# A change to a kernel

A Trainium2 kernel in raw Bass. Each change is traced through the code before it is run; then its result is given, and at the end why.

## The inputs

From the reference program:

~~~python
kernel_name = 'mk_cond_seq_d2_seqx_r2_78c132'
~~~

The reference program's inputs, by name, type and shape:

~~~text
x: float32 [4, 1024, 512]
cond_1024: float32 [4, 512]
L0_cond_ada_w: float32 [512, 3072]
L0_cond_ada_b: float32 [3072]
L0_cond_ssm_w1: float32 [512, 512]
L0_cond_ssm_b1: float32 [512]
L0_cond_ssm_w2: float32 [512, 512]
L0_cond_ssm_b2: float32 [512]
L0_cond_ff_w1: float32 [512, 1024]
L0_cond_ff_b1: float32 [1024]
L0_cond_ff_w2: float32 [1024, 512]
L0_cond_ff_b2: float32 [512]
L1_cond_ln_g: float32 [512]
L1_cond_ln_b: float32 [512]
L1_cond_Wg: float32 [512, 512]
L1_cond_bg: float32 [512]
L1_cond_Wb: float32 [512, 512]
L1_cond_bb: float32 [512]
L1_cond_Wqkv: float32 [1536, 512]
L1_cond_bqkv: float32 [1536]
L1_cond_Wp: float32 [512, 512]
L1_cond_bp: float32 [512]
L1_cond_W1: float32 [2048, 512]
L1_cond_b1: float32 [2048]
L1_cond_W2: float32 [512, 2048]
L1_cond_b2: float32 [512]
~~~

## The kernel

This version passes the check below. Parts that the changes do not touch are left out, as marked.

~~~python
from contextlib import ExitStack
import concourse.bass as bass
from concourse import mybir
P = 128
B, N, D = 4, 1024, 512
T = B * N
FF = 2 * D
H, HD = 16, 32
KT = D // P
FT = FF // P
CH = 512
NCH = T // CH
TT = CH // P
# ... lines 14 to 29 left out
HI, LO = 0, 1
TERMS = ((HI, HI), (HI, LO), (LO, HI))
# ... lines 32 to 35 left out
        last = pe.matmul(out, stationary(a), moving(b), start=start and n == 0, stop=stop and n == len(TERMS) - 1)
# ... lines 37 to 41 left out
def setup_stage(nc, sh, cond_t, ada_w, wg_t, wb_t, row_bias, lngb, colpack, neg_mask, ident_in, weights):
    with ExitStack() as ctx:
        def sb(name, shape, dt=F32):
            return ctx.enter_context(nc.sbuf_tensor(name, shape, dt))
        def sem(name):
            return ctx.enter_context(nc.semaphore(name))
# ... lines 48 to 59 left out
        raw_loaded = [sem(f"su_raw_loaded{i}") for i in range(2)]
        silu_ready = sem("su_silu_ready")
        row_ps_ready = sem("su_row_ps_ready")
        rows_ready = sem("su_rows_ready")
        gb_step = sem("su_gb_step")
        turned_ready = sem("su_turned_ready")
        mod_ready = sem("su_mod_ready")
        w_hi = sem("su_w_hi")
        w_lo = sem("su_w_lo")
        br_step = sem("su_br_step")
        rows_stored = sem("su_rows_stored")
        ps = sh.ps
        n_weights = len(weights)
        def raw_view(n):
            return raw_w[:, n % 2, :].rearrange("p (k n) -> p k n", n=weights[n].shape[-1])
        block = ctx.enter_context(nc.Block())
        @block.sync
        def _(sp):
            sp.dma_start(cond[:], cond_t).then_inc(consts_loaded, 16)
            sp.dma_start(bias4[:], row_bias.partition_broadcast(B)).then_inc(consts_loaded, 16)
            sp.dma_start(lngb4[:], lngb.partition_broadcast(B)).then_inc(consts_loaded, 16)
            sp.dma_start(sh.cols[:], colpack).then_inc(consts_loaded, 16)
            sp.dma_start(br_raw[:], sh.biasrows_in[0:2, :].partition_broadcast(2)).then_inc(consts_loaded, 16)
            sp.dma_start(sh.mask2[:], neg_mask).then_inc(consts_loaded, 16)
            sp.dma_start(sh.ident[:], ident_in).then_inc(consts_loaded, 16)
            for n in range(8):
                if n >= RING:
                    sp.wait_ge(row_ps_ready, n - RING + 1)
                src = ada_w[:, n * D:(n + 1) * D] if n < 6 else (wg_t if n == 6 else wb_t)
                sp.dma_start(mod_w[:, n % RING], src.rearrange("(k p) n -> p k n", p=P)).then_inc(mod_w_loaded[n % RING], 16)
        @block.scalar
        def _(act):
            for n in range(2):
                act.dma_start(raw_view(n), weights[n]).then_inc(raw_loaded[n], 16)
            act.wait_ge(consts_loaded, 7 * 16)
            nc.scalar.activation(silu[:], cond[:], ACT.Silu).then_inc(silu_ready, 1)
            for n in range(n_weights):
                act.wait_ge(raw_loaded[n % 2], 16 * (n // 2 + 1))
                nc.scalar.copy(sh.w0[:, HI, n, :], raw_w[:, n % 2, :]).then_inc(w_hi, 1)
                if n >= 1 and n + 1 < n_weights:
                    act.wait_ge(w_lo, n)
                    act.dma_start(raw_view(n + 1), weights[n + 1]).then_inc(raw_loaded[(n + 1) % 2], 16)
        @block.tensor
        def _(pe):
            pe.wait_ge(silu_ready, 1)
            for n in range(8):
                pe.wait_ge(mod_w_loaded[n % RING], 16 * (n // RING + 1))
                act_t = silu if n < 6 else cond
                for k in range(KT):
                    last = pe.matmul(ps[n][0:B, :], act_t[:, k, :], mod_w[:, n % RING, k, :], start=k == 0, stop=k == KT - 1)
                last.then_inc(row_ps_ready, 1)
            pe.wait_ge(rows_ready, 8)
            pe.wait_ge(gb_step, 3)
            for i, row in enumerate(TURNED):
                for k in range(KT):
                    at = (i * KT + k) * B
                    last = pe.transpose(ps[0][:, at:at + B], rows[:, row, k * P:(k + 1) * P], sh.ident[0:B, 0:B])
            last.then_inc(turned_ready, 1)
        @block.vector
        def _(dve):
            nc.vector.memset(sh.ones2[:].bitcast(F32), 1.0)
            nc.vector.memset(sh.ones_col[:], 1.0)
            dve.wait_ge(consts_loaded, 7 * 16)
            nc.vector.tensor_copy(br_hi[:], br_raw[:]).then_inc(br_step, 1)
            dve.wait_ge(br_step, 1)
            nc.vector.scalar_tensor_tensor(sh.bias_rows[:], br_hi[:].bitcast(F32), sh.mask2[:, 0:1], br_raw[:], ALU.mult, ALU.add).then_inc(br_step, 1)
            for n in range(n_weights):
                dve.wait_ge(w_hi, n + 1)
                nc.vector.tensor_tensor(sh.w0[:, LO, n, :], raw_w[:, n % 2, :], sh.w0[:, HI, n, :].bitcast(F32), ALU.subtract).then_inc(w_lo, 1)
            for n in range(8):
                dve.wait_ge(row_ps_ready, n + 1)
                one = 1.0 if n in (SCALE_MSA, SCALE_MLP) else 0.0
                nc.vector.scalar_tensor_tensor(rows[:, n, :], ps[n][0:B, :], one, bias4[:, n, :], ALU.add, ALU.add).then_inc(rows_ready, 1)
            dve.wait_ge(rows_ready, 8)
            nc.vector.tensor_tensor(rows[:, SLN_S, :], rows[:, GAMMA, :], lngb4[:, 0, :], ALU.mult).then_inc(gb_step, 1)
            nc.vector.tensor_tensor(rows[:, SLN_T, :], rows[:, GAMMA, :], lngb4[:, 1, :], ALU.mult).then_inc(gb_step, 1)
            dve.wait_ge(gb_step, 2)
            nc.vector.tensor_tensor(rows[:, SLN_T, :], rows[:, SLN_T, :], rows[:, BETA, :], ALU.add).then_inc(gb_step, 1)
            dve.wait_ge(turned_ready, 1)
            nc.vector.tensor_copy(sh.mod[:].rearrange("p a k b -> p (a k b)"), ps[0][:, 0:len(TURNED) * KT * B]).then_inc(mod_ready, 1)
# ... lines 140 to 146 stand in the diff
            for i, row in enumerate(SPREAD):
                pool.dma_start(sh.rows_d[i], rows[:, row, :]).then_inc(rows_stored, 16)
            pool.wait_ge(rows_stored, 16 * len(SPREAD))
            pool.wait_ge(mod_ready, 1)
def l0_stage(nc, sh, x_in):
    with ExitStack() as ctx:
        def sb(name, shape, dt=F32):
            return ctx.enter_context(nc.sbuf_tensor(name, shape, dt))
        def sem(name):
            return ctx.enter_context(nc.semaphore(name))
        x = sb("l0_x", [P, TT, D])
        x1 = sb("l0_x1", [P, 2, TT, D])
        xn = sb("l0_xn", [P, TT, D])
        nt = sb("l0_nt", [P, 2, KT, CH], F32R)
        ht = sb("l0_ht", [P, 2, KT, CH], F32R)
        hf = sb("l0_hf", [P, 2, FT, CH], F32R)
        gt = sb("l0_gt", [P, 2, CH])
        gate = sb("l0_gate", [P, 2, D])
        stats = sb("l0_stats", [P, 2, TT, 6])
        mv = sb("l0_mv", [P, 2, TT, 2])
        ve = sb("l0_ve", [P, 2, TT])
        rstd = sb("l0_rstd", [P, 2, TT])
        x_loaded = sem("l0_x_loaded")
        gate_loaded = [sem("l0_gate_msa_loaded"), sem("l0_gate_mlp_loaded")]
        xn_ready = [sem("l0_xn1_ready"), sem("l0_xn2_ready")]
        turned = [sem("l0_t1_done"), sem("l0_t2_done")]
        turned_taken = [sem("l0_t1_taken"), sem("l0_t2_taken")]
        gt_full = sem("l0_gt_full")
        gt_hi = sem("l0_gt_hi")
        gt_lo = sem("l0_gt_lo")
        l1_done = sem("l0_l1_done")
        l2_done = sem("l0_l2_done")
        f1_done = sem("l0_f1_done")
        f2_done = sem("l0_f2_done")
        gated = [sem("l0_l2_gated"), sem("l0_f2_gated")]
        x1_ready = sem("l0_x1_ready")
        x2_ready = sem("l0_x2_ready")
        x1_free = sem("l0_x1_free")
        stats_ready = [sem("l0_stats1_ready"), sem("l0_stats2_ready")]
        mv_ready = [sem("l0_mv1_ready"), sem("l0_mv2_ready")]
        ve_ready = [sem("l0_ve1_ready"), sem("l0_ve2_ready")]
        rstd_ready = [sem("l0_rstd1_ready"), sem("l0_rstd2_ready")]
        ps = sh.ps
        w1 = [sh.w0[:, a, 0, :].rearrange("p (k n) -> p k n", k=KT) for a in (HI, LO)]
        w2 = [sh.w0[:, a, 1, :].rearrange("p (k n) -> p k n", k=KT) for a in (HI, LO)]
        fw1 = [sh.w0[:, a, 2:4, :].rearrange("p a (k n) -> p (a k) n", n=FF) for a in (HI, LO)]
        fw2 = [sh.w0[:, a, 4:6, :].rearrange("p a (k n) -> p (a k) n", n=D) for a in (HI, LO)]
        x_v = x_in.rearrange("(s t p) d -> s p t d", s=NCH, p=P)
        x2_v = sh.x2_d.rearrange("(s t p) d -> s p t d", s=NCH, p=P)
        PER = 4 + KT + KT + FT
        U_L1, U_T2, U_T1, U_F1 = 0, 4, 8, 12
        def uses(s, at):
            return at - U_T1 if s is None else KT + PER * s + at
        def before(s):
            return None if isinstance(s, int) and s == 0 else s - 1
        def banks(parity, flip):
            lo = 4 * ((parity + flip) % 2)
            return ps[lo:lo + 4]
        block = ctx.enter_context(nc.Block())
        @block.sync
        def _(sp):
            def load_x(s):
                sp.dma_start(x[:], x_v[s]).then_inc(x_loaded, 16)
            def load_gate(which, b):
                sp.dma_start(gate[:, which, :], sh.rows_d[which, b].partition_broadcast(P)).then_inc(gate_loaded[which], 16)
            def step(s, parity, b_next, first, last):
                if not last:
                    sp.wait_ge(x1_ready, TT * (s + 1))
                    load_x(s + 1)
                    if parity == 1:
                        load_gate(0, b_next)
                if not first:
                    store(s - 1, 1 - parity)
                    if parity == 0 and not last:
                        load_gate(1, b_next)
            def store(s, slot):
                sp.wait_ge(x2_ready, TT * (s + 1))
                sp.dma_start(x2_v[s], x1[:, slot]).then_inc(x1_free, 16)
            load_x(0)
            load_gate(0, 0)
# ... lines 227 to 231 left out
            step(NCH - 1, 1, None, False, True)
            store(NCH - 1, 1)
            sp.wait_ge(x1_free, 16 * (NCH + 2))
        @block.tensor
        def _(pe):
# ... lines 237 to 299 left out
            step(NCH - 1, 1, False, True)
            second_ff(NCH - 1, banks(0, 0), U_F1 - KT)
        @block.scalar
        def _(act):
            def slot_free(u):
                return [] if isinstance(u, int) and u < 2 else [(gt_hi, u - 1), (gt_lo, u - 1)]
# ... lines 306 to 330 left out
            step(NCH - 1, 1, B - 1, None, True)
        @block.vector
        def _(dve):
            def hi_parts(u0, n, dst):
                for i in range(n):
                    dve.wait_ge(gt_full, u0 + i + 1)
                    nc.vector.tensor_copy(dst[:, HI, i, :], gt[:, i % 2, :]).then_inc(gt_hi, 1)
            def ln_stats(which, s, src):
                for t in range(TT):
                    nc.vector.bn_stats(stats[:, which, t, :], src[:, t, :]).then_inc(stats_ready[which], 1)
                for t in range(TT):
                    wait_apart(dve, sh.dve_passed, [(stats_ready[which], TT * s + t + 1)])
                    nc.vector.bn_aggr(mv[:, which, t, :], stats[:, which, t, :]).then_inc(mv_ready[which], 1)
            def ln_apply(which, s, src, other_turned):
                dve.wait_ge(rstd_ready[which], s + 1)
                for t in range(TT):
                    if other_turned is not None:
                        dve.wait_ge(turned[1 - which], TT * other_turned + t + 1)
                    nc.vector.tensor_scalar(xn[:, t, :], src[:, t, :], mv[:, which, t, 0:1], rstd[:, which, t:t + 1],
                                            ALU.subtract, ALU.mult).then_inc(xn_ready[which], 1)
            def residual(which, s, half, src, dst, done, ready):
                for t in range(TT):
                    dve.wait_ge(done, TT * s + t + 1)
                    nc.vector.tensor_tensor(half[t][:], half[t][:], gate[:, which, :], ALU.mult).then_inc(gated[which], 1)
# ... lines 355 to 359 left out
            def step(s, parity, b, b_prev, first, last):
                lo, hi = banks(parity, 0), banks(parity, 1)
                hi_parts(uses(s, U_L1), KT, ht)
# ... lines 363 to 375 left out
                hi_parts(uses(s, U_T2), KT, ht)
                if not last:
                    hi_parts(uses(s, U_T1), KT, nt)
                hi_parts(uses(s, U_F1 - (KT if last else 0)), FT, hf)
# ... lines 380 to 383 left out
            hi_parts(uses(None, U_T1), KT, nt)
# ... lines 385 to 388 left out
            step(NCH - 1, 1, B - 1, B - 1, False, True)
            second_residual(NCH - 1, 1, banks(0, 0), B - 1)
        @block.gpsimd
        def _(pool):
            def lo_parts(u0, n, dst):
                for i in range(n):
                    pool.wait_ge(gt_hi, u0 + i + 1)
                    nc.gpsimd.tensor_tensor(dst[:, LO, i, :], gt[:, i % 2, :], dst[:, HI, i, :].bitcast(F32),
                                            ALU.subtract).then_inc(gt_lo, 1)
            def inv_std(which, s):
                pool.wait_ge(mv_ready[which], TT * (s + 1))
                nc.gpsimd.tensor_tensor(ve[:, which, :], mv[:, which, :, 1], sh.eps[:, 0], ALU.add).then_inc(ve_ready[which], 1)
                pool.wait_ge(ve_ready[which], s + 1)
# ... lines 402 to 417 left out
            step(NCH - 1, True)
def qkv_stage(nc, sh, wqkv):
    with ExitStack() as ctx:
        def sb(name, shape, dt=F32):
            return ctx.enter_context(nc.sbuf_tensor(name, shape, dt))
        def sem(name):
            return ctx.enter_context(nc.semaphore(name))
# ... lines 425 to 437 left out
        mv = sb("qk_mv", [P, TT, 2])
# ... lines 439 to 446 left out
        stats_ready, mv_ready = sem("qk_stats_ready"), sem("qk_mv_ready")
        ve_ready, rstd_ready = sem("qk_ve_ready"), sem("qk_rstd_ready")
# ... lines 449 to 457 left out
        x_v = sh.x2_d.rearrange("(s t p) d -> s p t d", s=NCH, p=P)
        block = ctx.enter_context(nc.Block())
        @block.sync
        def _(sp):
# ... lines 462 to 478 left out
            sp.wait_ge(qk_free, 16 * NM * (NCH + 1))
        @block.tensor
        def _(pe):
# ... lines 482 to 489 left out
            def step(s, parity, last):
                pe.wait_ge(gt_hi, KT * (s + 1))
                pe.wait_ge(gt_lo, KT * (s + 1))
                for m in range(NM):
                    if m >= KT and not (isinstance(s, int) and s == 0):
# ... lines 495 to 516 left out
            step(NCH - 1, 1, True)
        @block.scalar
        def _(act):
            def styled(s, b):
                for k in range(KT):
                    waits = [(turned, TT * (s + 1))]
                    if not (isinstance(s, int) and s == 0 and k < 2):
# ... lines 524 to 528 left out
            def step(s, b, b_next, half):
                for m in range(NM):
                    act.wait_ge(qk_done, NM * s + m + 1)
                    act.wait_ge(qk_free, 16 * NM * (s + 1))
                    nc.scalar.activation(qk[:, m, HI, :], ps[m][:], ACT.Identity,
# ... lines 534 to 548 left out
            for c in range(3):
                act.wait_ge(raw_loaded[c], 16)
                nc.scalar.copy(w[:, HI, c], raw[:, c]).then_inc(w_hi, 1)
# ... lines 552 to 556 left out
            step(NCH - 1, B - 1, None, 1)
            act.wait_ge(v_free, 16 * TT * (NCH + 1))
        @block.vector
        def _(dve):
            def norm(s, slot, loads):
# ... lines 562 to 564 left out
                for t in range(TT):
                    wait_apart(dve, sh.dve_passed, [(stats_ready, TT * s + t + 1)])
                    nc.vector.bn_aggr(mv[:, t, :], stats[:, t, :]).then_inc(mv_ready, 1)
                dve.wait_ge(rstd_ready, s + 1)
                for t in range(TT):
                    if not (isinstance(s, int) and s == 0):
                        dve.wait_ge(turned, TT * (s - 1) + t + 1)
                    nc.vector.tensor_scalar(xn[:, t, :], x[:, slot, t, :], mv[:, t, 0:1], rstd[:, t:t + 1],
                                            ALU.subtract, ALU.mult).then_inc(xn_ready, 1)
            def hi_parts(s, parity):
                for k in range(KT):
                    dve.wait_ge(gt_full, KT * s + k + 1)
                    nc.vector.tensor_copy(nt[:, parity, HI, k, :], gt[:, k % 2, :]).then_inc(gt_hi, 1)
            def step(s, parity, loads):
                if loads is not None:
                    norm(s + 1, 1 - parity, loads)
                for m in range(NM):
                    dve.wait_ge(qk_hi, NM * s + m + 1)
                    nc.vector.scalar_tensor_tensor(qk[:, m, LO, :], ps[m][:], sh.cols[:, C_BQ + m:C_BQ + m + 1],
                                                   qk[:, m, HI, :].bitcast(F32), ALU.add, ALU.subtract).then_inc(qk_lo, 1)
                if loads is not None:
                    hi_parts(s + 1, 1 - parity)
# ... lines 587 to 592 left out
            nc.vector.scalar_tensor_tensor(bv[:], bv_hi[:].bitcast(F32), sh.mask2[:, 0:1], bv_raw[:], ALU.mult, ALU.add).then_inc(bv_step, 1)
            for c in range(3):
                dve.wait_ge(w_hi, c + 1)
                nc.vector.tensor_tensor(w[:, LO, c], raw[:, c], w[:, HI, c].bitcast(F32), ALU.subtract).then_inc(w_lo, 1)
            hi_parts(0, 0)
# ... lines 598 to 601 left out
            step(NCH - 1, 1, None)
        @block.gpsimd
        def _(pool):
            def inv_std(s):
                pool.wait_ge(mv_ready, TT * (s + 1))
                nc.gpsimd.tensor_tensor(ve[:], mv[:, :, 1], sh.eps[:, 1], ALU.add).then_inc(ve_ready, 1)
                pool.wait_ge(ve_ready, s + 1)
                nc.gpsimd.tensor_tensor(rstd[:], ve[:], sh.minus_half[:], ALU.pow).then_inc(rstd_ready, 1)
            def lo_parts(s, parity):
                for k in range(KT):
                    pool.wait_ge(gt_hi, KT * s + k + 1)
                    nc.gpsimd.tensor_tensor(nt[:, parity, LO, k, :], gt[:, k % 2, :],
                                            nt[:, parity, HI, k, :].bitcast(F32), ALU.subtract).then_inc(gt_lo, 1)
# ... lines 615 to 623 left out
def attention_stage(nc, sh, wp_t):
    with ExitStack() as ctx:
        def sb(name, shape, dt=F32):
            return ctx.enter_context(nc.sbuf_tensor(name, shape, dt))
        def sem(name):
            return ctx.enter_context(nc.semaphore(name))
# ... lines 630 to 692 left out
        def _(sp):
            def load_stack(g, slot):
                for row, part in enumerate((HI, LO, HI)):
                    src = sh.qk_d[1, part, g].rearrange("(j d) n -> d j n", d=HD)
                    sp.dma_start(ks[HD * row:HD * (row + 1), slot].bitcast(F32), src).then_inc(stack_loaded[slot], 16)
                for half in range(QH):
                    for row, part in enumerate((HI, HI, LO)):
# ... lines 700 to 707 left out
            def store(g, half):
                sp.wait_ge(out_ready, halves(g, half))
                sp.dma_start(sh.at_d[g, :, half * CH:(half + 1) * CH], out[:, half]).then_inc(out_free[half], 16)
            def group(g, slot, nth=None, first=False, load=True, with_next=True):
# ... lines 712 to 715 left out
                if not first:
                    store(g - 1, 0)
                if with_next:
                    place_neg(g + 1, (slot + 1) % RING, 0)
                if not first:
                    store(g - 1, 1)
# ... lines 722 to 725 left out
            for half in range(QH):
                store(G - 1, half)
# ... lines 728 to 730 left out
        def _(pe):
            def max_unit(unit, keys):
                g, slot, half, u, n = unit
                j, c = u // TT, u % TT
                if keys == 0 and not (isinstance(n, int) and n < 2):
# ... lines 736 to 738 left out
            def turn_neg(g, half):
                pe.wait_ge(neg_ready, 2 * halves(g, half))
                if not (isinstance(g, int) and g == 0):
                    pe.wait_ge(den_taken, halves(g, half) - 2)
                pe.transpose(den_ps[0:2 * UNITS, 0:P], neg[:].rearrange("p a n -> p (a n)"), sh.ident[:]).then_inc(negt_done, 1)
            def energies(g, slot, i, j):
                if not (isinstance(g, int) and HG * (STEPS * g + i) + j < 2):
# ... lines 746 to 748 left out
            def av(g, slot, i):
                kc = i % KC
                pe.wait_ge(exp_done, HG * (STEPS * g + i + 1))
                if kc == 0 and not (isinstance(g, int) and g == 0 and i == 0):
# ... lines 753 to 758 left out
            def den(g, pair, turned=None):
                pe.wait_ge(pair_ready, PAIRS * g + pair + 1)
                n = pair % (KC // 2)
                if n == 0 and not (isinstance(g, int) and g == 0 and pair == 0):
# ... lines 763 to 818 left out
        def _(act):
            def take_neg(g, half):
                act.wait_ge(negt_done, halves(g, half))
                if not (isinstance(g, int) and g == 0 and half == 0):
                    act.wait_ge(negm_loaded, 32 * (halves(g, half) - 1))
                nc.scalar.copy(neg_t[:], den_ps[0:2 * UNITS, 0:P]).then_inc(negt_taken, 1)
            def take_av(g, half):
                act.wait_ge(av_done, STEPS * g + KC * (half + 1))
                if not (isinstance(g, int) and g == 0):
                    act.wait_ge(out_ready, halves(g, half) - 2)
                nc.scalar.activation(av_sb[:, half], av_ps[:], ACT.Copy, scale=SOFTMAX_SCALE).then_inc(av_taken, 1)
            def take_den(g, half):
                act.wait_ge(den_done, KC // 2 * halves(g, half))
                if not (isinstance(g, int) and g == 0):
# ... lines 833 to 857 left out
            nc.scalar.copy(sh.wp[:, HI], wp_raw[:]).then_inc(wp_split, 1)
# ... lines 859 to 863 left out
        def _(dve):
# ... lines 865 to 867 left out
            def negate_max(g, half):
                dve.wait_ge(max_done, UNITS * halves(g, half))
                if not (isinstance(g, int) and g == 0 and half == 0):
                    dve.wait_ge(negt_done, halves(g, half) - 1)
                nc.vector.tensor_scalar(neg[:, HI, :].bitcast(F32R), mrow[:, half], -1.0, None, ALU.mult).then_inc(neg_ready, 1)
                dve.wait_ge(neg_ready, 2 * halves(g, half) - 1)
                nc.vector.scalar_tensor_tensor(neg[:, LO, :], mrow[:, half], -1.0, neg[:, HI, :], ALU.mult, ALU.subtract).then_inc(neg_ready, 1)
            def invert(g, half, piece):
                if piece == 0:
                    dve.wait_ge(den_taken, halves(g, half))
                    if not (isinstance(g, int) and g == 0):
                        dve.wait_ge(out_ready, halves(g, half) - 2)
                cols = slice(piece * PC, (piece + 1) * PC)
                nc.vector.reciprocal(rden[:, half, cols], den_sb[:, half, cols]).then_inc(rden_ready, 1)
            def group(g, slot, nth=None, first=False, load=True, with_next=True):
                for i in range(STEPS):
                    units = units_of_step(g, slot, i, with_next)
                    for unit in units[0:1]:
                        take_max(*unit)
                    if i >= 12:
                        invert(g, 0, i - 12)
                    elif not first:
                        invert(g - 1, *((1, i - 4) if i >= 4 else (0, i + 4)))
                    for unit in units[1:2]:
                        take_max(*unit)
                    if i == TURN[1] - 1:
                        negate_max(g, 1)
                    if with_next and i == TURN[0] - 1:
                        negate_max(g + 1, 0)
            nc.vector.memset(ks[96:98].bitcast(F32), 1.0).then_inc(ones_ready, 1)
            nc.vector.memset(rden[:], 1.0).then_inc(out_free[0], 16)
            nc.vector.memset(den_sb[:], 1.0).then_inc(out_free[1], 16)
            for n in range(FIRST_UNITS):
                take_max(0, 0, n // UNITS, n % UNITS, n)
                if n == UNITS - 1:
                    negate_max(0, 0)
            dve.wait_ge(bp_loaded, 16)
            nc.vector.tensor_copy(bp_hi[:], bp_raw[:]).then_inc(bp_step, 1)
            dve.wait_ge(bp_step, 1)
            nc.vector.scalar_tensor_tensor(sh.bp[:], bp_hi[:].bitcast(F32), sh.mask2[:, 0:1], bp_raw[:], ALU.mult, ALU.add)
            groups(dve, group)
            for piece in range(4, PIECES):
                invert(G - 1, 0, piece)
            for piece in range(PIECES):
                invert(G - 1, 1, piece)
        @block.gpsimd
        def _(pool):
            def finish(g, half):
                pool.wait_ge(av_taken, halves(g, half))
                pool.wait_ge(rden_ready, PIECES * halves(g, half))
                pool.wait_ge(out_free[half], 16 * (g + 1))
                nc.gpsimd.tensor_tensor(out[:, half], av_sb[:, half], rden[:, half], ALU.mult).then_inc(out_ready, 1)
            def group(g, slot, nth=None, first=False, load=True, with_next=True):
                for pair in range(PAIRS):
                    if pair in (1, 5) and not first:
                        finish(g - 1, pair // 4)
                    pool.wait_ge(exp_done, HG * (STEPS * g + 2 * pair + 2))
                    if not (first and pair < 2):
                        pool.wait_ge(den_done, PAIRS * g + pair - 1)
                    a = 2 * pair % 4
                    nc.gpsimd.tensor_tensor(psum2[:, pair % 2], probs[:, a], probs[:, a + 1], ALU.add).then_inc(pair_ready, 1)
            pool.wait_ge(wp_split, 1)
            nc.gpsimd.tensor_tensor(sh.wp[:, LO], wp_raw[:], sh.wp[:, HI].bitcast(F32), ALU.subtract)
            groups(pool, group)
            for half in range(QH):
                finish(G - 1, half)
def out_stage(nc, sh, y_out):
    with ExitStack() as ctx:
        def sb(name, shape, dt=F32):
            return ctx.enter_context(nc.sbuf_tensor(name, shape, dt))
        def sem(name):
            return ctx.enter_context(nc.semaphore(name))
        a_f = sb("o_a", [P, 2, KT, CH])
        a_s = sb("o_as", [P, 2, 2, KT, CH], F32R)
        x = sb("o_x", [P, 2, TT, D])
        h1 = sb("o_h1", [P, 2, TT, D])
        z = sb("o_z", [P, 2, TT, D])
        st = sb("o_st", [P, 2, 2, D])
        stats = sb("o_stats", [P, TT, 6])
        mv = sb("o_mv", [P, TT, 2])
        ve = sb("o_ve", [P, TT])
        rstd = sb("o_rstd", [P, TT])
        neg_mean = sb("o_neg_mean", [P, TT])
        shift = sb("o_shift", [P, TT])
# ... lines 952 to 962 stand in the diff
        z_free = [sem("o_z_free0"), sem("o_z_free1")]
        ps = sh.ps
        x_v = sh.x2_d.rearrange("(s t p) d -> s p t d", s=NCH, p=P)
        y_v = y_out.rearrange("(s t p) d -> s p t d", s=NCH, p=P)
        def chunks(eng, chunk):
            for half in range(2):
                chunk(half, 0, half, first=True)
            with eng.Fori(1, B - 1) as b:
                for half in range(2):
                    chunk(2 * b + half, b, half)
            for half in range(2):
                chunk(2 * (B - 1) + half, B - 1, half, last=True)
        block = ctx.enter_context(nc.Block())
        @block.sync
        def _(sp):
            def load_a(b, half):
                for k in range(KT):
                    sp.dma_start(a_f[:, half, k], sh.at_d[KT * b + k, :, half * CH:(half + 1) * CH]).then_inc(a_loaded[half], 16)
            def load_x(b, half):
                sp.dma_start(x[:, half], x_v[2 * b + half]).then_inc(x_loaded[half], 16)
            def load_st(b, half):
                for i in range(2):
# ... lines 985 to 991 stand in the diff
                sp.wait_ge(y_ready, TT * (s + 1))
                sp.dma_start(y_v[s], z[:, half]).then_inc(z_free[half], 16)
                if not last:
                    load_st(b + 1, half)
            for half in range(2):
                load_a(0, half)
                load_x(0, half)
                load_st(0, half)
            chunks(sp, chunk)
            for half in range(2):
                sp.wait_ge(z_free[half], 16 * (B + 1))
        @block.tensor
        def _(pe):
            def chunk(s, b, half, first=False, last=False):
# ... lines 1006 to 1012 stand in the diff
                    for k in range(KT):
                        ins = split_product(pe, acc[:], lambda a: a_s[:, half, a, k, t * P:(t + 1) * P],
                                            lambda a: sh.wp[:, a, k, :], False, k == KT - 1)
                    ins.then_inc(p_done, 1)
            chunks(pe, chunk)
        @block.scalar
        def _(act):
            def hi_parts(s, b, half, first):
                act.wait_ge(a_loaded[half], 16 * KT * (b + 1))
                if not first:
                    act.wait_ge(p_done, TT * (s - 1))
# ... lines 1024 to 1036 stand in the diff
        @block.vector
        def _(dve):
            def scale(s, half, t):
                dve.wait_ge(z_norm, TT * s + t + 1)
                nc.vector.tensor_tensor(z[:, half, t, :], z[:, half, t, :], st[:, half, 0, :], ALU.mult).then_inc(z_scaled, 1)
            def finish(s, half):
                for t in range(TT):
                    dve.wait_ge(z_scaled, TT * s + t + 1)
                    dve.wait_ge(h1t_ready, TT * s + t + 1)
                    nc.vector.tensor_tensor(z[:, half, t, :], z[:, half, t, :], h1[:, half, t, :], ALU.add).then_inc(y_ready, 1)
            def chunk(s, b, half, first=False, last=False):
                dve.wait_ge(x_loaded[half], 16 * (b + 1))
                alone = isinstance(s, int) and s == 0
                if not alone:
                    dve.wait_ge(st_loaded[1 - half], 32 * (b + half))
                if not first:
                    dve.wait_ge(y_ready, TT * (s - 1))
                for t in range(TT):
                    dve.wait_ge(p_done, TT * s + t + 1)
                    nc.vector.tensor_tensor(h1[:, half, t, :], ps[4 * half + t][:], x[:, half, t, :], ALU.add).then_inc(h1_ready, 1)
                    if not alone:
                        scale(s - 1, 1 - half, t)
                    dve.wait_ge(h1_ready, TT * s + t + 1)
                    nc.vector.bn_stats(stats[:, t, :], h1[:, half, t, :]).then_inc(stats_ready, 1)
# ... lines 1061 to 1070 stand in the diff
                scale(NCH - 1, 1, t)
            finish(NCH - 1, 1)
# ... lines 1073 to 1079 stand in the diff
            def chunk(s, b, half, first=False, last=False):
                pool.wait_ge(mv_ready, TT * (s + 1))
# ... lines 1082 to 1091 stand in the diff
                pool.wait_ge(st_loaded[half], 32 * (b + 1))
                for t in range(TT):
                    pool.wait_ge(z_norm, TT * s + t + 1)
                    nc.gpsimd.tensor_tensor(h1[:, half, t, :], h1[:, half, t, :], st[:, half, 1, :], ALU.add).then_inc(h1t_ready, 1)
            for half in range(2):
                lo_parts(half, half)
            chunks(pool, chunk)
def build(nc, x, cond_t, ada_w, wg_t, wb_t, row_bias, lngb, colpack, biasrows, neg_mask, ident, w1, w2, fw1, fw2, wqkv, wp_t, y,
          stages=5):
    with ExitStack() as ctx:
        sh = Shared()
        def sb(name, shape, dt=F32):
            return ctx.enter_context(nc.sbuf_tensor(name, shape, dt))
        sh.psum = ctx.enter_context(nc.psum_tensor("banks", [P, 8, CH], F32))
        sh.ps = [sh.psum[:, i] for i in range(8)]
        sh.ident = sb("ident_sb", [P, P])
        sh.cols = sb("cols", [P, NCOL])
        sh.mod = sb("mod", [P, len(TURNED), KT, B])
        sh.ones2 = sb("ones2", [2, P], F32R)
# ... lines 1111 to 1117 stand in the diff
        sh.rows_d = nc.dram_tensor("rows_scratch", [len(SPREAD), B, D], F32, kind="Internal").ap()
        sh.x2_d = nc.dram_tensor("x2_scratch", [T, D], F32, kind="Internal").ap()
        sh.qk_d = nc.dram_tensor("qk_scratch", [2, 2, G, P, N], F32, kind="Internal").ap()
        sh.v_d = nc.dram_tensor("v_scratch", [G, P, KC, P], F32, kind="Internal").ap()
        sh.at_d = nc.dram_tensor("attn_scratch", [G, P, N], F32, kind="Internal").ap()
        weights = [w1.rearrange("(k p) n -> p k n", p=P), w2.rearrange("(k p) n -> p k n", p=P)]
        weights += [fw1[256 * i:256 * (i + 1)].rearrange("(k p) n -> p k n", p=P) for i in range(2)]
        weights += [fw2[512 * i:512 * (i + 1)].rearrange("(k p) n -> p k n", p=P) for i in range(2)]
        with ExitStack() as l0:
            sh.w0 = l0.enter_context(nc.sbuf_tensor("l0_weights", [P, 2, 6, 2048], F32R))
            sh.bias_rows = l0.enter_context(nc.sbuf_tensor("bias_rows", [2, 2, D], F32R))
            setup_stage(nc, sh, cond_t, ada_w, wg_t, wb_t, row_bias, lngb, colpack, neg_mask, ident, weights)
            if stages >= 2:
                l0_stage(nc, sh, x)
        if stages >= 3:
            qkv_stage(nc, sh, wqkv)
        sh.wp = sb("wp", [P, 2, KT, D], F32R)
        sh.bp = sb("bp", [2, D], F32R)
        if stages >= 4:
            attention_stage(nc, sh, wp_t)
        if stages >= 5:
            out_stage(nc, sh, y)
def layout(i):
    import numpy as np
    a = {k: np.asarray(v) for k, v in i.items()}
    f = "L0_cond_", "L1_cond_"
    cols = lambda v: v.reshape(-1, P).T
    by_kind = a[f[1] + "Wqkv"].reshape(D, 3, D)
    b_kind = a[f[1] + "bqkv"].reshape(D, 3)
    out = {
        "x": a["x"].reshape(T, D),
        "cond_t": a["cond_1024"].T.reshape(KT, P, B).transpose(1, 0, 2),
        "ada_w": a[f[0] + "ada_w"],
        "wg_t": a[f[1] + "Wg"].T,
        "wb_t": a[f[1] + "Wb"].T,
        "row_bias": np.concatenate([a[f[0] + "ada_b"].reshape(6, D), a[f[1] + "bg"][None], a[f[1] + "bb"][None]]),
        "lngb": np.stack([a[f[1] + "ln_g"], a[f[1] + "ln_b"]]),
        "colpack": np.concatenate([cols(a[f[0] + "ssm_b1"]), cols(a[f[0] + "ff_b1"]), cols(b_kind[:, 0]), cols(b_kind[:, 1])], 1),
        "biasrows": np.stack([a[f[0] + "ssm_b2"], a[f[0] + "ff_b2"], b_kind[:, 2], a[f[1] + "bp"]]),
        "neg_mask": np.array([[0.0], [-1.0]], np.float32),
        "ident": np.eye(P, dtype=np.float32),
        "w1": a[f[0] + "ssm_w1"],
        "w2": a[f[0] + "ssm_w2"],
        "fw1": a[f[0] + "ff_w1"],
        "fw2": a[f[0] + "ff_w2"],
        "wqkv": by_kind.transpose(1, 2, 0),
        "wp_t": a[f[1] + "Wp"].T,
    }
    return {k: np.ascontiguousarray(v) for k, v in out.items()}
def kernel(**inputs):
    import concourse.bacc as bacc
    from concourse.bass_utils import run_bass_kernel_spmd
    nc = bacc.Bacc("TRN2", target_bir_lowering=False, num_devices=1)
    arrays = layout(inputs)
    args = {k: nc.dram_tensor(k, v.shape, mybir.dt.from_np(v.dtype), kind="ExternalInput").ap() for k, v in arrays.items()}
    y = nc.dram_tensor("y", (T, D), F32, kind="ExternalOutput").ap()
    build(nc, y=y, **args)
    got = run_bass_kernel_spmd(nc, [arrays], core_ids=[0])
    return got.results[0]["y"].reshape(B, N, D)
~~~

## The check

Each version is built for the chip and then run in the instruction-level simulator with its race detector on. The run must end, and the outputs must be finite and agree with the reference within bounds. A version can fail by a data race, a semaphore race, a deadlock, NaN or inf, wrong values, a read of memory that it has not written, or a refusal by the build. The simulator fills memory that was never written with NaN and refuses most reads of bytes that still belong to an earlier tile.

## Change 1, to the kernel above

~~~diff
--- before.py
+++ after.py
@@ -140,7 +140,6 @@
         @block.gpsimd
         def _(pool):
             nc.gpsimd.memset(sh.minus_half[:], -0.5)
-            nc.gpsimd.memset(sh.minus_one[:], -1.0)
             nc.gpsimd.memset(sh.eps[:, 0], L0_EPS)
             nc.gpsimd.memset(sh.eps[:, 1], L1_EPS)
             pool.wait_ge(gb_step, 3)
@@ -952,11 +951,12 @@
         a_loaded = [sem("o_a_loaded0"), sem("o_a_loaded1")]
         x_loaded = [sem("o_x_loaded0"), sem("o_x_loaded1")]
         st_loaded = [sem("o_st_loaded0"), sem("o_st_loaded1")]
-        a_hi, a_lo = sem("o_a_hi"), sem("o_a_lo")
+        a_hi, a_lo, a_lo_last = sem("o_a_hi"), sem("o_a_lo"), sem("o_a_lo_last")
         p_done = sem("o_p_done")
         h1_ready = sem("o_h1_ready")
         stats_ready, mv_ready = sem("o_stats_ready"), sem("o_mv_ready")
         ve_ready, rstd_ready, shift_ready = sem("o_ve_ready"), sem("o_rstd_ready"), sem("o_shift_ready")
+        neg_mean_ready = sem("o_neg_mean_ready")
         z_norm, z_scaled = sem("o_z_norm"), sem("o_z_scaled")
         h1t_ready = sem("o_h1t_ready")
         y_ready = sem("o_y_ready")
@@ -985,7 +985,8 @@
                     sp.dma_start(st[:, half, i], sh.rows_d[2 + i, b].partition_broadcast(P)).then_inc(st_loaded[half], 16)
             def chunk(s, b, half, first=False, last=False):
                 if not last:
-                    sp.wait_ge(a_lo, KT * (s + 1))
+                    sp.wait_ge(a_lo, (KT - 1) * (s + 1))
+                    sp.wait_ge(a_lo_last, s + 1)
                     load_a(b + 1, half)
                     sp.wait_ge(h1_ready, TT * (s + 1))
                     load_x(b + 1, half)
@@ -1006,7 +1007,8 @@
                 if not first:
                     pe.wait_ge(h1_ready, TT * (s - 1))
                 pe.wait_ge(a_hi, KT * (s + 1))
-                pe.wait_ge(a_lo, KT * (s + 1))
+                pe.wait_ge(a_lo, (KT - 1) * (s + 1))
+                pe.wait_ge(a_lo_last, s + 1)
                 for t in range(TT):
                     acc = ps[4 * half + t]
                     pe.matmul(acc[:], sh.ones2[:], sh.bp[:], start=True, stop=False)
@@ -1024,13 +1026,13 @@
                 for k in range(KT):
                     nc.scalar.copy(a_s[:, half, HI, k], a_f[:, half, k]).then_inc(a_hi, 1)
             def chunk(s, b, half, first=False, last=False):
+                if not last:
+                    hi_parts(s + 2, b + 1, half, False)
                 act.wait_ge(shift_ready, s + 1)
                 act.wait_ge(z_free[half], 16 * (b + 1))
                 for t in range(TT):
                     nc.scalar.activation(z[:, half, t, :], h1[:, half, t, :], ACT.Identity,
                                          bias=shift[:, t:t + 1], scale=rstd[:, t:t + 1]).then_inc(z_norm, 1)
-                if not last:
-                    hi_parts(s + 2, b + 1, half, False)
             for half in range(2):
                 hi_parts(half, 0, half, True)
             chunks(act, chunk)
@@ -1061,10 +1063,23 @@
                 for t in range(TT):
                     wait_apart(dve, sh.dve_passed, [(stats_ready, TT * s + t + 1)])
                     nc.vector.bn_aggr(mv[:, t, :], stats[:, t, :]).then_inc(mv_ready, 1)
+                dve.wait_ge(mv_ready, TT * (s + 1))
+                if not alone:
+                    dve.wait_ge(shift_ready, s)
+                nc.vector.tensor_scalar(neg_mean[:], mv[:, :, 0], -1.0, None, ALU.mult).then_inc(neg_mean_ready, 1)
+                if not last:
+                    lo_part(s + 2, half)
                 if not alone:
                     finish(s - 1, 1 - half)
+            def lo_part(s, half):
+                k = KT - 1
+                dve.wait_ge(a_hi, KT * (s + 1))
+                nc.vector.tensor_tensor(a_s[:, half, LO, k], a_f[:, half, k], a_s[:, half, HI, k].bitcast(F32),
+                                        ALU.subtract).then_inc(a_lo_last, 1)
             nc.vector.memset(rstd[:], 0.0).then_inc(z_free[0], 16)
             nc.vector.memset(ve[:], 0.0).then_inc(z_free[1], 16)
+            for half in range(2):
+                lo_part(half, half)
             chunks(dve, chunk)
             dve.wait_ge(st_loaded[1], 32 * B)
             for t in range(TT):
@@ -1073,7 +1088,7 @@
         @block.gpsimd
         def _(pool):
             def lo_parts(s, half):
-                for k in range(KT):
+                for k in range(KT - 1):
                     pool.wait_ge(a_hi, KT * s + k + 1)
                     nc.gpsimd.tensor_tensor(a_s[:, half, LO, k], a_f[:, half, k], a_s[:, half, HI, k].bitcast(F32),
                                             ALU.subtract).then_inc(a_lo, 1)
@@ -1082,10 +1097,10 @@
                 if not (isinstance(s, int) and s == 0):
                     pool.wait_ge(z_norm, TT * s)
                 nc.gpsimd.tensor_tensor(ve[:], mv[:, :, 1], sh.eps[:, 1], ALU.add).then_inc(ve_ready, 1)
-                nc.gpsimd.tensor_tensor(neg_mean[:], mv[:, :, 0], sh.minus_one[:], ALU.mult).then_inc(ve_ready, 1)
-                pool.wait_ge(ve_ready, 2 * (s + 1))
+                pool.wait_ge(ve_ready, s + 1)
                 nc.gpsimd.tensor_tensor(rstd[:], ve[:], sh.minus_half[:], ALU.pow).then_inc(rstd_ready, 1)
                 pool.wait_ge(rstd_ready, s + 1)
+                pool.wait_ge(neg_mean_ready, s + 1)
                 nc.gpsimd.tensor_tensor(shift[:], neg_mean[:], rstd[:], ALU.mult).then_inc(shift_ready, 1)
                 if not last:
                     lo_parts(s + 2, half)
@@ -1111,7 +1126,6 @@
         sh.ones_col = sb("ones_col", [P, HD])
         sh.mask2 = sb("mask2", [2, 1])
         sh.minus_half = sb("minus_half", [P, TT])
-        sh.minus_one = sb("minus_one", [P, TT])
         sh.eps = sb("eps", [P, 2, TT])
         sh.act_passed, sh.dve_passed, sh.pe_passed = (ctx.enter_context(nc.semaphore(f"{e}_passed")) for e in ("act", "dve", "pe"))
         sh.biasrows_in = biasrows
~~~

### Trace

1. The diff in order:
 - Setup, Pool: the memset of `sh.minus_one` goes.
 - `out_stage` semaphores: `a_lo_last` and `neg_mean_ready` are added.
 - SP chunk: `a_lo` threshold becomes `(KT - 1) * (s + 1)`, plus `a_lo_last >= s + 1`, before `load_a(b + 1, half)` into `a_f[:, half]`.
 - PE chunk: the same two waits replace one.
 - ACT chunk: `hi_parts(s + 2, ...)` moves from after the `z` activations to the front.
 - DVE chunk: `neg_mean` is computed, then `lo_part(s + 2, half)` writes `a_s[:, half, LO, 3]`, then comes the old `finish(s - 1, ...)`. Two `lo_part` calls precede the chunks.
 - Pool: `lo_parts` covers k = 0..2; `ve_ready` counts one per chunk; there is a wait on `neg_mean_ready`.
 - Build: the `sh.minus_one` allocation goes.

2. `sh.minus_one`: the printed readers were only the removed Pool multiply. Lines 402 to 417 of `l0_stage` and a few others are left out, so another use there cannot be judged. No printed line names it after the change. The removed tensor is 16 bytes per partition.

3. Counts, with KT = 4, TT = 4, NCH = 8. Per chunk Pool adds 3 to `a_lo` and DVE adds 1 to `a_lo_last`. For s = 0 the thresholds are 3 and 1; for s = 3, 12 and 4; for s = 7, 24 and 8. Both producers issue in chunk order and each semaphore has one producing engine. The pair says that all four LO parts of chunk s are written. Each LO part waited on `a_hi`, so `a_f[:, half]` has been read by ACT, Pool and DVE before `load_a` overwrites it. The counts agree.

4. New DVE operands: `a_s[:, half, LO, k]` is SBUF F32R, and the inputs are two SBUF tensors starting at partition 0, the same form that DVE already uses on `w0` in setup. `tensor_scalar(neg_mean[:], mv[:, :, 0], -1.0, ...)` is a plain SBUF operation over `[P, 4]`. Both are legal by the printed forms.

5. `neg_mean`: does DVE overwrite it while Pool still reads the previous value? DVE waits `shift_ready >= s` when s > 0, and Pool's read of chunk s - 1 is the instruction that raises that count to s. The read of `mv` follows `dve.wait_ge(mv_ready, TT * (s + 1))`. Pool reads `neg_mean` after `neg_mean_ready >= s + 1`. For `ve`, `ve_ready >= s + 1` with one increment per chunk covers the write before the pow. Ordered both ways.

6. Does DVE's LO write race PE's reads of the same half? `lo_part(s + 2)` waits `a_hi >= KT * (s + 3)`. ACT raises that only after `act.wait_ge(p_done, TT * ((s + 2) - 1))`, which is TT * (s + 1), so PE has finished chunk s on this half. The same wait protects ACT's earlier HI writes. No race.

7. Start-up, before the chunks: SP loads `a` for b = 0, both halves, so each `a_loaded` gets 16 * 4 = 64. ACT does `hi_parts(0)` and `hi_parts(1)`, bringing `a_hi` to 8. DVE's `lo_part(0, 0)` waits 4 and `lo_part(1, 1)` waits 8; `a_lo_last` = 2. Pool brings `a_lo` to 6. PE can run chunks 0 and 1. This part progresses.

8. Chunk 0. SP passes `a_lo >= 3` and `a_lo_last >= 1`, issues `load_a(1, 0)`, which takes `a_loaded[0]` to 128, waits `h1_ready >= 4`, issues `load_x(1, 0)`, and then stands at `sp.wait_ge(y_ready, TT * (s + 1))`, that is 4. ACT's `hi_parts(2, 1, 0, False)` needs `a_loaded[0] >= 128` and `p_done >= 4`; both come, so `a_hi` = 12. DVE computes h1, statistics and `neg_mean`, and `lo_part(2, 0)` passes at `a_hi >= 12`. As s = 0 is `alone`, there is no `finish`. Pool raises `shift_ready` to 1, and ACT normalises z for chunk 0, `z_norm` = 4. Chunk 0 completes on DVE and ACT, while SP is held at `y_ready >= 4`.

9. Who raises `y_ready` to 4? Only `finish(0, 0)`, which DVE calls at the end of its chunk 1. In the changed order chunk 1 (b = 0, half = 1, `last` false) first executes `lo_part(s + 2, half)` = `lo_part(3, 1)`, whose wait is `dve.wait_ge(a_hi, KT * (s + 1))` with s = 3, that is 16.

10. Who raises `a_hi` from 12 to 16? ACT's `hi_parts(3, 1, 1, False)`, now at the front of ACT chunk 1. It starts with `act.wait_ge(a_loaded[half], 16 * KT * (b + 1))`, with b = 1 and half = 1: `a_loaded[1] >= 128`. That semaphore stands at 64 from the initial `load_a(0, 1)`.

11. Who adds the other 64? `load_a(1, 1)`, issued only in SP chunk 1. `chunks` runs chunk 0 to its end first, and SP chunk 0 is at `y_ready >= 4`. Lines 985 to 991 in the diff run straight into this wait, so no unseen line intervenes. The circle is: SP chunk 0 waits for `finish(0, 0)` on DVE; DVE stands before it in `lo_part(3, 1)` waiting `a_hi >= 16`; ACT waits `a_loaded[1] >= 128`; SP must issue that load after the store it is held on.

12. Can another path free it? Could `a_hi` reach 16 by another increment? Only `hi_parts` increments it, four per call, and three calls have run. Could `y_ready` rise elsewhere? Only `finish` touches it. The old order had DVE call `finish(0, 0)` with no wait on chunk 3's `a_hi`, so SP went on. The Trainium skill (debugging hangs page) lists an unsatisfiable set of semaphore waits as a usual kernel-level hang; this is one.

13. Other places: ACT standing in `hi_parts(3)` also withholds z of chunk 1, which merely adds to the stall. The `z_free` credits and Pool's `lo_parts(3, 1)` wait behind the same `a_hi`. No earlier race, NaN or build refusal was found in the printed lines.

14. Forecast: the stall in `out_stage` at chunk 1 does not depend on timing, since each wait has one producer and that producer is blocked in program order. It is certain on every schedule, while the `sh.minus_one` question in left-out lines stays open and cannot be counted. The run should stop with SP, ACT, DVE and, behind them, Pool and PE waiting for ever.

Verdict before the run: it deadlocks (chance of passing: 3 in 100).

### Result

The version deadlocked.

~~~text
DeadlockException: Deadlock detected!
simulate(): machine quiescent with 9 timeline(s) still parked — deadlock:
  Core 0: ACT waits for SP, SP waits for DVE, DVE waits for ACT.
  The program has branches, so an instruction said to be still to come may never run.
  Core 0: ACT is stuck at I-13175 (EventSemaphore, just before kernel.py:1027): o_a_loaded1 (Sem200) is 64 and must be >= 128. SP I-12654 (DMACopy, kernel.py:980) would add 16, but comes 4 instructions after I-12649, where SP is stuck; 7 more instructions would add to it.
  Core 0: SP is stuck at I-12649 (DMACopy, kernel.py:994): o_y_ready (Sem219) is 0 and must be >= 4. DVE I-13333 (TensorTensor, kernel.py:1048) would add 1, but comes 2 instructions after I-13330, where DVE is stuck; 23 more instructions would add to it.
  Core 0: DVE is stuck at I-13330 (TensorTensor, kernel.py:1077): o_a_hi (Sem205) is 12 and must be >= 16. ACT I-13176 (TensorCopy, kernel.py:1027) would add 1, but comes 1 instruction after I-13175, where ACT is stuck; 11 more instructions would add to it.
  Core 0: PL is stuck at I-13692 (TensorTensor, kernel.py:1093): o_a_hi (Sem205) is 12 and must be >= 13. ACT I-13176 (TensorCopy, kernel.py:1027) would add 1, but comes 1 instruction after I-13175, where ACT is stuck; 11 more instructions would add to it.
  Core 0: PE is stuck at I-12981 (Reg
~~~

## Trying a fix

Steps 9 to 11 found it: DVE's `lo_part(3, 1)` is parked at `o_a_hi` 12 of 16, ACT at `o_a_loaded1` 64 of 128, SP at `o_y_ready` 0 of 4. A repair can free `finish(s - 1, 1 - half)` from that wait; swapping the two calls suffices.

~~~diff
--- before.py
+++ after.py
@@ -1068,8 +1068,8 @@
                     dve.wait_ge(shift_ready, s)
                 nc.vector.tensor_scalar(neg_mean[:], mv[:, :, 0], -1.0, None, ALU.mult).then_inc(neg_mean_ready, 1)
-                if not last:
-                    lo_part(s + 2, half)
                 if not alone:
                     finish(s - 1, 1 - half)
+                if not last:
+                    lo_part(s + 2, half)
             def lo_part(s, half):
                 k = KT - 1
~~~

In chunk 1, `finish(0, 0)` needs only z of chunk 0 and Pool's `h1t_ready`, both available without chunk 3's load. `y_ready` reaches 4, SP issues `load_a(1, 1)`, and `a_hi` reaches 16. Later chunks repeat this order: PE chunk s uses the LO part from DVE chunk s - 2. Counts and buffers stay unchanged. A race that the deadlock hid remains possible, but the waits traced for `a_f`, `a_s` and `neg_mean` order every reuse. Chance of passing: 92 in 100.

The patched version passed the check.

The run confirms that calling `finish(s - 1, 1 - half)` before `lo_part(s + 2, half)` removes the deadlock and that no race appears in the simulator; the patched version was not run on a chip. The patch cures the fault and leaves every count and wait of change 1 in place. It gives up only the early place of DVE's LO part, which now follows the four adds of `finish`.

## Why change 1 failed

Each engine runs its instructions in program order, so a wait whose increment lies behind another wait is not met before that one, and a circle of such waits never ends; the code and the message both show this circle. Before the change, DVE reached `finish` with no wait on a later chunk's `a_hi`. Pool alone made the LO parts, and it added to `h1` for chunk s - 1 before it turned to chunk s's `lo_parts(s + 2, half)`. The debugging page of the Trainium skill lists unsatisfiable semaphore waits as a cause of hangs, so a chip would hang too (not run).

The trace in hindsight. The forecast was right, and steps 8 to 11 decided it. Step 13's `lo_parts(3, 1)` on Pool matches the message's wait for 13, which is 4 * 3 + 0 + 1.

Step 2 left a possible use of `sh.minus_one` in left-out lines open. The patched version also lacks that tensor and was built and run, so that doubt is settled. It keeps the split `a_lo` and `a_lo_last` counts and the `neg_mean` handshake, and its pass agrees with steps 3, 5 and 6.

To carry over. When a change prefetches work for a later chunk ahead of the step that finishes an earlier one, follow the prefetch's wait back to the load that feeds it. Check that the loading queue does not issue that load behind a store which needs that very finish. The same holds for any wait moved ahead of other work on its engine: no increment that it needs may depend on that work.
